# A change to a kernel

A Trainium2 kernel in raw Bass. Each change is traced through the code before it is run; then its result is given, and at the end why.

## The inputs

From the reference program:

~~~python
kernel_name = 'mk_gnn_resnorm_d1_gnn_r8_062f89'
_drawn_inputs = setup_inputs
def setup_inputs(seed: int=0):
    np.random.seed(seed)
    _w = jnp.asarray
    def _rec_inputs():
        import jax
        import jax.numpy as jnp
        _gk = jax.random.key(seed)
        x = -0.0003713 + 1 * jax.random.normal(jax.random.fold_in(_gk, 1), (12500, 256), jnp.float32)
        src = jax.random.randint(jax.random.fold_in(_gk, 2), (200000,), 0, 12500, jnp.int32)
        dst = jax.random.randint(jax.random.fold_in(_gk, 3), (200000,), 0, 12500, jnp.int32)
        _o = jnp.argsort(dst, stable=True)
        src = src[_o]
        dst = dst[_o]
        return (x, src, dst)
    x, src, dst = _rec_inputs()
    def _L0_gnn_setup():
        import jax, jax.numpy as jnp
        import numpy as np
        N_NODES = 6250
        N_EDGES = 50000
        D_IN = 256
        EMBED = 256
        HEADS = 8
        HEAD_DIM = EMBED // HEADS
        def mish(x):
            return x * jnp.tanh(jax.nn.softplus(x))
        key = jax.random.key(seed)
        ks = jax.random.split(key, 8)
        nodes = jax.random.normal(ks[0], (N_NODES, D_IN), dtype=jnp.float32)
        senders = jax.random.randint(ks[1], (N_EDGES,), 0, N_NODES, dtype=jnp.int32)
        receivers = jax.random.randint(ks[2], (N_EDGES,), 0, N_NODES, dtype=jnp.int32)
        s = 1.0 / np.sqrt(D_IN)
        Wi = jax.random.normal(ks[3], (D_IN, HEADS, HEAD_DIM), dtype=jnp.float32) * s
        bi = jnp.zeros((HEADS, HEAD_DIM), dtype=jnp.float32)
        Wj = jax.random.normal(ks[4], (D_IN, HEADS, HEAD_DIM), dtype=jnp.float32) * s
        bj = jnp.zeros((HEADS, HEAD_DIM), dtype=jnp.float32)
        a_w = jax.random.normal(ks[5], (HEAD_DIM,), dtype=jnp.float32) / np.sqrt(HEAD_DIM)
        a_b = jnp.zeros((), dtype=jnp.float32)
        return {'nodes': nodes, 'senders': senders, 'receivers': receivers, 'Wi': Wi, 'bi': bi, 'Wj': Wj, 'bj': bj, 'a_w': a_w, 'a_b': a_b}
    _L0_gnn_all = _L0_gnn_setup()
    _L0_gnn_in = {k: v for k, v in _L0_gnn_all.items() if k in ('Wi', 'bi', 'Wj', 'bj', 'a_w', 'a_b')}
    del _L0_gnn_all
    return {'x': x, 'src': src, 'dst': dst, 'L0_gnn_Wi': _L0_gnn_in['Wi'], 'L0_gnn_bi': _L0_gnn_in['bi'], 'L0_gnn_Wj': _L0_gnn_in['Wj'], 'L0_gnn_bj': _L0_gnn_in['bj'], 'L0_gnn_a_w': _L0_gnn_in['a_w'], 'L0_gnn_a_b': _L0_gnn_in['a_b']}
def setup_inputs(seed=0):
    import zlib
    import numpy as np
    out = dict(_drawn_inputs(seed))
    spreads = {'L0_gnn_bi': (0.0, 0.1), 'L0_gnn_bj': (0.0, 0.735)}
    factors = {}
    for name, (base, spread) in spreads.items():
        noise = np.random.default_rng([zlib.crc32(name.encode()), seed]).standard_normal(out[name].shape)
        drawn = base * np.exp(spread * noise) if base else spread * noise
        out[name] = jnp.asarray(drawn.astype(out[name].dtype))
    for name, factor in factors.items():
        out[name] = (out[name] * factor).astype(out[name].dtype)
    return out
~~~

## The kernel

This version passes the check below. Parts that the changes do not touch are left out, as marked.

~~~python
from contextlib import ExitStack
import concourse.bass as bass
from concourse import mybir
F32 = mybir.dt.float32
F32R = mybir.dt.float32r
I32 = mybir.dt.int32
ALU = mybir.AluOpType
ACT = mybir.ActivationFunctionType
P = 128
D = 256
HEADS = 8
HD = D // HEADS
TILES = 18
GROUP = 3
GROUPS = TILES // GROUP
COLS = GROUP * P
BLOCK_EDGES = TILES * P
FRAME = TILES + 2
ROW = D + HEADS
XBUFS = 4
BATCH = 3
BIG = 1.0e30
STEP = 2.0 ** 90
NO_NODE = 1 << 14
E_MAX = 1.0e9
EPS = 1e-5
class Block_:
    def __init__(self, u, c, blocks, least=0):
        self.u, self.c, self.blocks, self.least = u, c, blocks, least
        self.fixed = isinstance(u, int)
    def shift(self, d):
        return Block_(self.u, self.c + d, self.blocks, self.least)
    @property
    def exists(self):
        if not self.fixed:
            assert self.c >= -3 * self.least
            return True
        return 0 <= 3 * self.u + self.c < self.blocks
    @property
    def is_last(self):
        return self.fixed and 3 * self.u + self.c == self.blocks - 1
    @property
    def buf(self):
        return self.c % 3
    @property
    def index(self):
        return self.u * 3 + self.c
    def count(self, per_block, more=0):
        return self.u * (3 * per_block) + (self.c * per_block + more)
    def uses(self, per_use):
        return self.u * per_use + (self.c // 3 + 1) * per_use
    def positive(self, per_block, more=0):
        return (3 * self.least + self.c) * per_block + more > 0
def behind(i, g, lag):
    s = g - lag
    return i.shift(s // GROUPS), s % GROUPS
def gnn_program(nc, x, src, dst, wi, bi, wj, bj, aw, ab, out):
    n_nodes, n_edges = x.shape[0], src.shape[0]
    blocks = -(-n_nodes // P)
# ... lines 60 to 63 left out
    s_dram = nc.dram_tensor("sent_rows", [blocks * P, D], F32).ap()
    r_dram = nc.dram_tensor("received_rows", [blocks * P, 2 * D], F32).ap()
    srcp = nc.dram_tensor("src_padded", [n_edges + BLOCK_EDGES], I32).ap()
    dstp = nc.dram_tensor("dst_padded", [edge_tiles * P + BLOCK_EDGES], I32).ap()
    state = nc.dram_tensor("node_states", [(blocks + 1) * P, ROW + HEADS], F32).ap()
    ptr_dram = nc.dram_tensor("row_starts", [bounds], I32).ap()
    ctx = ExitStack()
    with ctx:
        def sb(name, shape, dt=F32):
            return ctx.enter_context(nc.sbuf_tensor(name, shape, dt))
        def sem(name):
            return ctx.enter_context(nc.semaphore(name))
        ident = sb("ident", [P, P])
        node_col = sb("node_col", [P, P])
        w_sb = sb("w_sb", [P, 2, 2 * D])
        bias = sb("bias", [P, 2 * D])
# ... lines 80 to 87 left out
        bound_i = sb("bound_i", [P, 1], I32)
        bound = sb("bound", [P, 1])
        before = sb("before", [P, edge_tiles])
        n_tiles_before = sb("n_tiles_before", [P, 1])
        at_tile = sb("at_tile", [P, 1])
        at_tile_i = sb("at_tile_i", [P, 1], I32)
        edge_row = sb("edge_row", [P, P], I32)
        before_row = sb("before_row", [P, P])
        n_before = sb("n_before", [P, 1])
        starts_i = sb("starts_i", [P, 1], I32)
        starts = sb("starts", [1, bounds], I32)
        xt = sb("xt", [P, XBUFS, D])
        xT = sb("xT", [P, 2, 2, P])
        sr = sb("sr", [P, XBUFS, 2 * D])
        rhl = sb("rhl", [P, XBUFS, 2, D], F32R)
        src_i = sb("src_i", [P, 3, TILES], I32)
        dst_i = sb("dst_i", [P, 3, TILES], I32)
        s_buf = sb("s_buf", [P, 3, TILES, ROW])
        r_buf = sb("r_buf", [P, 3, 2, D], F32R)
        nbase = sb("nbase", [P, 3])
        dl = sb("dl", [P, 3, TILES])
        dlb = sb("dlb", [P, 3, TILES])
        sel = sb("sel", [P, 3, TILES, P])
        selT = sb("selT", [P, 2, COLS], F32R)
        e_buf = sb("e_buf", [P, 2, 2, COLS])
# ... lines 113 to 119 left out
        penf = sb("penf", [HEADS, 2, P])
        penb = sb("penb", [HEADS, 2, P])
        tf = sb("tf", [HEADS, P])
        tb = sb("tb", [HEADS, P])
        carry = sb("carry", [HEADS, 2, P])
# ... lines 125 to 137 left out
        rs1 = sb("rs1", [P, 1])
        y_buf = sb("y_buf", [P, 3, D])
        drops = sb("drops", [P, 1])
        unfit = sb("unfit", [1, 4])
        runs = sb("runs", [1, blocks])
        plan = sb("plan", [1, 1], I32)
        aw_row = sb("aw_row", [P, HD])
        g_src = sb("g_src", [P, 1], I32)
        g_dst = sb("g_dst", [P, 1], I32)
        g_node = sb("g_node", [P, 1], I32)
        g_row = sb("g_row", [P, 1], I32)
        g_dstf = sb("g_dstf", [P, 1])
        g_sp = sb("g_sp", [P, ROW])
        g_r = sb("g_r", [P, 2 * D])
        g_old = sb("g_old", [P, ROW + HEADS])
        g_new = sb("g_new", [P, ROW + HEADS])
        g_like = sb("g_like", [P, P])
        g_pen = sb("g_pen", [P, P])
        g_logit0 = sb("g_logit0", [P, HEADS])
        g_logit = sb("g_logit", [P, HEADS])
        g_max = sb("g_max", [P, HEADS])
        g_drop = sb("g_drop", [P, HEADS])
        g_args = sb("g_args", [P, 2, HEADS])
        g_fade = sb("g_fade", [P, HEADS])
        h_flat = h_buf[:, :, :, :].rearrange("p a b c -> p (a b c)")
        g_z, g_e, g_h = (h_flat[:, n * D:(n + 1) * D] for n in range(3))
        g_masked = e_buf[:, :, :, :].rearrange("p a b c -> p (a b c)")[:, 0:HEADS * P].rearrange(
            "p (h e) -> p h e", e=P)
        sel_flat = sel[:, :, :, :].rearrange("p a b c -> p (a b c)")
        edge_here = sel_flat[:, 0:edge_tiles].bitcast(I32)
        edge_next = sel_flat[:, edge_tiles:2 * edge_tiles].bitcast(I32)
        above = sel_flat[:, 2 * edge_tiles:3 * edge_tiles]
        z_ps = ctx.enter_context(nc.psum_tensor("z_ps", [P, 2, 2, 512], F32))
        pm = ctx.enter_context(nc.psum_tensor("pm", [P, 4, 512], F32))
        selT_ps = pm[:, 0, 0:COLS]
        acc_ps = pm[:, 1, 0:ROW]
        lt_ps = pm[0:32 * GROUP, 2, 0:P]
        misc = pm[:, 3, :]
        edge_first_ps = misc[0:HEADS, 0:2 * P]
# ... lines 177 to 181 left out
        def frame_flat(t, k):
            return t[:, k].rearrange("p h f -> p (h f)")
        s_const = sem("s_const")
# ... lines 185 to 187 left out
        s_pool_const = sem("s_pool_const")
        s_dve_const = sem("s_dve_const")
        s_firsts_f = sem("s_firsts_f")
        s_bc = sem("s_bc")
        s_at = sem("s_at")
        s_edge_row = sem("s_edge_row")
        s_starts_i = sem("s_starts_i")
        s_starts_d = sem("s_starts_d")
        s_starts = sem("s_starts")
        s_setup = sem("s_setup")
        s_xt = [sem(f"s_xt{a}") for a in range(XBUFS)]
        s_xtr = sem("s_xtr")
        s_xT = sem("s_xT")
        s_proj = sem("s_proj")
        s_sr = sem("s_sr")
        s_rhi = sem("s_rhi")
        s_rlo = sem("s_rlo")
        s_s_out = [sem(f"s_s_out{a}") for a in range(XBUFS)]
        s_r_out = [sem(f"s_r_out{a}") for a in range(XBUFS)]
        src_in = [sem(f"src_in{k}") for k in range(3)]
        dst_in = [sem(f"dst_in{k}") for k in range(3)]
        r_in = [sem(f"r_in{k}") for k in range(3)]
        x_in = [sem(f"x_in{k}") for k in range(3)]
        gathered = [[sem(f"gathered{k}_{g}") for g in range(GROUPS)] for k in range(3)]
        y_out = sem("y_out")
# ... lines 213 to 231 left out
        pens_done = sem("pens_done")
        scan_done = sem("scan_done")
        scan_tr = sem("scan_tr")
        tscan_done = sem("tscan_done")
        carry_done = sem("carry_done")
# ... lines 237 to 285 left out
        block = ctx.enter_context(nc.Block())
        def iterations(eng, body, first=-1, last=None, peeled=1):
            last = blocks + 3 if last is None else last
            turns = max((blocks - 2) // 3, peeled)
            for c in range(first, min(3 * peeled, last + 1)):
                body(Block_(0, c, blocks))
            if turns > peeled:
                with eng.Fori(peeled, turns) as u:
                    for c in range(3):
                        body(Block_(u, c, blocks, peeled))
            for c in range(3 * turns, last + 1):
                body(Block_(0, c, blocks))
        def projected_tiles(eng, body):
            turns = (blocks - 1) // XBUFS
            for a in range(XBUFS):
                body(0, a)
            if turns > 1:
                with eng.Fori(1, turns) as v:
                    for a in range(XBUFS):
                        body(v, a)
            for a in range(blocks - XBUFS * turns):
                body(turns, a)
        def past(v, a, n):
            return (XBUFS * v + a if isinstance(v, int) else XBUFS + a) >= n
        def stored(a):
            return 16 * -(-(blocks - a) // XBUFS)
        @block.sync
        def _(sp):
            sp.dma_start(firsts_i[0:1, :], dst.rearrange("(a e) -> a e", a=1)[:, 0:n_edges:P],
                         allow_slow_non_contiguous=True).then_inc(s_first, 16)
            for k in range(2):
                sp.dma_start(w_sb[:, k, 0:D], wi[k * P:(k + 1) * P, :]).then_inc(s_const, 16)
                sp.dma_start(w_sb[:, k, D:2 * D], wj[k * P:(k + 1) * P, :]).then_inc(s_const, 16)
            sp.dma_start(bias[:, 0:D], bi.broadcast_to([P, D])).then_inc(s_const, 16)
            sp.dma_start(bias[:, D:2 * D], bj.broadcast_to([P, D])).then_inc(s_const, 16)
            for g in range(P // HD):
                sp.dma_start(aw_sb[g * HD:(g + 1) * HD, :], aw).then_inc(s_const, 16)
            sp.dma_start(ab_sb[:, :], ab.broadcast_to([P, 1])).then_inc(s_const, 16)
            sp.dma_start(aw_row[:, :], aw.rearrange("c a -> a c").broadcast_to([P, HD])).then_inc(s_const, 16)
            sp.dma_start(srcp[0:n_edges], src).then_inc(s_pad, 16)
            sp.dma_start(dstp[0:n_edges], dst).then_inc(s_pad, 16)
# ... lines 327 to 332 left out
            def load_rows(v, a):
                rows = last_rows if isinstance(v, int) and XBUFS * v + a == blocks - 1 else P
                if past(v, a, XBUFS):
                    sp.wait_ge(s_xtr, v * XBUFS + (a - XBUFS + 1))
                    sp.sem_inc(sp_passed, 1)
                sp.dma_start(xt[0:rows, a, :], x[bass.ds(v * (XBUFS * P) + a * P, rows), :]).then_inc(s_xt[a], 16)
            def store_r(v, a):
                sp.wait_ge(s_rlo, v * XBUFS + (a + 1))
                sp.sem_inc(sp_passed, 1)
                sp.dma_start(r_dram[bass.ds(v * (XBUFS * P) + a * P, P), :],
                             rhl[:, a].bitcast(F32).rearrange("p a b -> p (a b)")).then_inc(s_r_out[a], 16)
            def project(v, a):
                load_rows(v, a)
                if past(v, a, XBUFS):
                    store_r(v - 1, a)
# ... lines 348 to 382 left out
                def load_x(i):
                    old, k = i.shift(-3), i.buf
                    rows = last_rows if i.is_last else P
                    first_row = i.count(P)
                    if old.exists:
                        sp.wait_ge(yx_done, old.count(1, 1))
                        sp.sem_inc(sp_passed, 1)
                    sp.dma_start(x_buf[0:rows, k, :], x[bass.ds(first_row, rows), :]).then_inc(x_in[k], 16)
                def store_y(b):
                    rows = last_rows if b.is_last else P
                    first_row = b.count(P)
                    sp.wait_ge(y_done, b.count(1, 1))
                    sp.sem_inc(sp_passed, 1)
                    sp.dma_start(out[bass.ds(first_row, rows), :], y_buf[0:rows, b.buf, :]).then_inc(y_out, 16)
                    sp.wait_ge(y_out, b.count(16, 16))
                    sp.sem_inc(y_free, 1)
# ... lines 399 to 401 left out
                def body(i):
                    if i.shift(2).exists:
                        load(i.shift(2))
                    if i.exists:
                        load_x(i)
                    if i.shift(-4).exists:
                        store_y(i.shift(-4))
# ... lines 409 to 421 left out
                def finish(b, rows):
                    sp.dma_start(g_old[:, :], state[bass.ds(b * P, P), :]).then_inc(g_rows_in, 16)
                    sp.dma_start(x_buf[0:rows, 0, :], x[bass.ds(b * P, rows), :]).then_inc(g_rows_in, 16)
                    sp.wait_ge(y_done, b + 1)
                    sp.sem_inc(sp_passed, 1)
                    sp.dma_start(out[bass.ds(b * P, rows), :], y_buf[0:rows, 0, :]).then_inc(y_out, 16)
                    sp.wait_ge(y_out, b * 16 + 16)
                    sp.sem_inc(sp_passed, 1)
# ... lines 430 to 439 left out
        def _(pool):
# ... lines 441 to 460 left out
            def store_s(v, a):
                pool.wait_ge(s_sr, v * XBUFS + (a + 1))
                pool.sem_inc(pool_passed, 1)
                pool.dma_start(s_dram[bass.ds(v * (XBUFS * P) + a * P, P), :],
                               sr[:, a, 0:D]).then_inc(s_s_out[a], 16)
# ... lines 466 to 468 left out
            def refine(before):
                def step(n):
                    pool.wait_ge(newton, before * 5 + n)
                    pool.sem_inc(pool_passed, 1)
                pool.wait_ge(rs0_done, before + 1)
                pool.sem_inc(pool_passed, 1)
                pool.tensor_scalar(nt[:, 0:1], mv[:, 1:2], EPS, None, ALU.add).then_inc(newton, 1)
                step(1)
                pool.tensor_tensor(nt[:, 1:2], nt[:, 0:1], rs0[:, :], ALU.mult).then_inc(newton, 1)
                step(2)
                pool.tensor_tensor(nt[:, 2:3], nt[:, 1:2], rs0[:, :], ALU.mult).then_inc(newton, 1)
                step(3)
                pool.tensor_scalar(nt[:, 3:4], nt[:, 2:3], -0.5, 1.5, ALU.mult, ALU.add).then_inc(newton, 1)
                step(4)
                pool.tensor_tensor(rs1[:, :], nt[:, 3:4], rs0[:, :], ALU.mult).then_inc(newton, 1)
            def blocks_path():
                def gather(j, g):
                    k, old = j.buf, j.shift(-3)
                    if old.exists:
                        pool.wait_ge(out_done, old.count(GROUPS, g + 1))
                        pool.sem_inc(pool_passed, 1)
                    for t in range(GROUP * g, GROUP * (g + 1)):
                        pool.indirect_dma_start(
                            out=s_buf[:, k, t, 0:D], out_offset=None, in_=s_dram,
                            in_offset=bass.IndirectOffsetOnAxis(ap=src_i[:, k, t:t + 1], axis=0),
                        ).then_inc(gathered[k][g], 16)
                def penalties(b):
                    pool.wait_ge(ends_done, b.count(1, 1))
                    pool.sem_inc(pool_passed, 1)
                    if b.positive(1):
                        pool.wait_ge(carry_done, b.count(1))
                        pool.sem_inc(pool_passed, 1)
                    pool.tensor_tensor(penf[:, :, 1:P], dts[:, 1:2, 0:P - 1].broadcast_to([HEADS, 2, P - 1]),
                                       dts[:, ::-1, 1:P], ALU.subtract)
                    pool.tensor_tensor(penb[:, :, 0:P - 1], dts[:, :, 0:P - 1],
                                       dts[:, 0:1, 1:P].broadcast_to([HEADS, 2, P - 1]),
                                       ALU.subtract).then_inc(pens_done, 1)
                def body(j):
                    if j.exists:
                        pool.wait_ge(src_in[j.buf], j.uses(16))
                        pool.sem_inc(pool_passed, 1)
                    for g in range(GROUPS):
                        if j.exists:
                            gather(j, g)
                        if g == 1 and j.shift(-2).exists:
                            penalties(j.shift(-2))
                        b = j.shift(-4)
                        if g == 3 and b.exists:
                            refine(b.count(1))
# ... lines 518 to 537 left out
                    pool.sem_inc(g_tile_over, 1)
                with pool.Fori(0, blocks) as b:
                    refine(b)
            pool.wait_ge(s_plan, 1)
            plan_now = pool.value_load(plan[0:1, 0:1], min_val=0, max_val=1)
            with pool.If(plan_now == 0):
                blocks_path()
            with pool.Else():
                tiles_path()
        @block.scalar
        def _(act):
            act.preload_act_table_set("natural_log_exp_and_others")
            def project(v, a):
                act.wait_ge(s_xtr, v * XBUFS + (a + 1))
                if past(v, a, 2):
                    act.wait_ge(s_proj, v * XBUFS + (a - 1))
                act.activation(xT[:, a % 2].rearrange("p k n -> p (k n)"), z_ps[:, a % 2, 0, 0:2 * P],
                               ACT.Copy).then_inc(s_xT, 1)
                if past(v, a, 1):
                    split_hi(v, a - 1)
            def split_hi(v, a):
                act.wait_ge(s_sr, v * XBUFS + (a + 1))
                if past(v, a, XBUFS):
                    act.wait_ge(s_r_out[a % XBUFS], (v + a // XBUFS) * 16)
                act.activation(rhl[:, a % XBUFS, 0, :], sr[:, a % XBUFS, D:2 * D], ACT.Copy).then_inc(s_rhi, 1)
            projected_tiles(act, project)
            split_hi(0, blocks - 1)
            def blocks_path():
                def slot(i, g):
                    par = g % 2
                    if i.exists:
                        act.wait_ge(z_done, i.count(GROUPS, g + 1))
                        act.activation(e_buf[:, par], z_ps[:, par, :, 0:COLS], ACT.Exp).then_inc(exp_done, 1)
                    j, h = behind(i, g, 1)
                    if j.exists:
# ... lines 573 to 576 left out
                    if i.exists:
                        act.wait_ge(cut_done, i.count(GROUPS, g + 1))
                        act.activation(e_buf[:, par], e_buf[:, par], ACT.Square, bias=1.0).then_inc(sq_done, 1)
                    b = i.shift(-1)
                    if g == GROUPS - 1 and b.exists:
# ... lines 582 to 585 left out
                    if j.exists:
                        act.wait_ge(selT_tr, j.count(GROUPS, h + 1))
                        act.activation(selT[:, par, :], selT_ps, ACT.Copy).then_inc(selT_done, 1)
                    j, h = behind(i, g, 3)
                    if j.exists and h % BATCH == BATCH - 1:
# ... lines 591 to 593 left out
                        act.activation(
                            logit[:, j.buf, :, first:first + BATCH * GROUP].rearrange("p h (v t) -> p t v h", t=GROUP),
                            ltt_ps.rearrange("p (t q) -> p t q", t=GROUP)[:, :, 0:BATCH * HEADS].rearrange(
                                "p t (v h) -> p t v h", h=HEADS),
                            ACT.Identity, bias=ab_sb[:, 0:1]).then_inc(logit_done, 1)
                    b = i.shift(-1)
                    if b.exists and g == 1:
                        act.wait_ge(ends_tr, b.count(1, 1))
                        if b.positive(1):
                            act.wait_ge(pens_done, b.count(1))
                        act.activation(dts[:, :, :].rearrange("h a p -> h (a p)"), edge_first_ps,
                                       ACT.Copy).then_inc(ends_done, 1)
                    j, h = behind(i, g, 2)
                    if j.exists and h % BATCH == BATCH - 1:
                        w = h // BATCH
                        act.wait_ge(score_done, j.count(GROUPS, h + 1))
                        if j.positive(2, w):
                            act.wait_ge(ltt_done, j.count(2, w))
                        act.activation(lts[:, :], lt_ps, ACT.Copy).then_inc(lt_done, 1)
                    b = i.shift(-3)
                    if g == 2 and b.exists:
                        act.wait_ge(mv_done, b.count(1, 1))
                        act.activation(lnv[:, :], mv[:, 1:2], ACT.Ln, bias=eps_sb[:, 0:1]).then_inc(lnv_done, 1)
                    if i.exists:
                        act.wait_ge(sq_done, i.count(GROUPS, g + 1))
                        act.activation(e_buf[:, par], e_buf[:, par], ACT.Ln, bias=1.0).then_inc(ln_done, 1)
                    if g == 2 and b.exists:
                        act.wait_ge(lnv_done, b.count(1, 1))
                        act.activation(rs0[:, :], lnv[:, :], ACT.Exp, scale=-0.5).then_inc(rs0_done, 1)
                def body(i):
                    for g in range(GROUPS):
                        slot(i, g)
                iterations(act, body)
            def tiles_path():
                with act.Fori(0, edge_tiles) as t:
                    act.wait_ge(g_z_done, t + 1)
                    act.activation(g_e, g_z, ACT.Exp).then_inc(g_e_done, 1)
                    act.wait_ge(g_cut_done, t + 1)
                    act.activation(g_e, g_e, ACT.Square, bias=1.0).then_inc(g_q_step, 1)
                    act.wait_ge(g_q_step, t * 2 + 1)
                    act.activation(g_e, g_e, ACT.Ln, bias=1.0).then_inc(g_q_step, 1)
                    act.wait_ge(g_q_step, t * 2 + 2)
                    act.activation(g_e, g_e, ACT.Exp, scale=-1.0).then_inc(g_r_done, 1)
# ... lines 637 to 639 left out
                def finish(b):
                    act.wait_ge(mv_done, b + 1)
                    act.activation(lnv[:, :], mv[:, 1:2], ACT.Ln, bias=eps_sb[:, 0:1]).then_inc(lnv_done, 1)
                    act.wait_ge(lnv_done, b + 1)
                    act.activation(rs0[:, :], lnv[:, :], ACT.Exp, scale=-0.5).then_inc(rs0_done, 1)
# ... lines 645 to 650 left out
            with act.Else():
                tiles_path()
        @block.tensor
        def _(pe):
            pe.wait_ge(s_pool_const, 5)
            pe.wait_ge(s_firsts_f, 1)
            for c in range(0, edge_tiles, 512):
                m = min(512, edge_tiles - c)
                last = pe.matmul(pm[:, c // 512, 0:m], ones_row[0:1, :], firsts[0:1, c:c + m],
                                 start=True, stop=True)
            last.then_inc(s_bc, 1)
            def product(v, a):
                pe.wait_ge(s_xT, v * XBUFS + (a + 1))
                if past(v, a, 2):
                    pe.wait_ge(s_sr, v * XBUFS + (a - 1))
                for k in range(2):
                    last = pe.matmul(z_ps[:, a % 2, 1, :], xT[:, a % 2, k, :], w_sb[:, k, :], start=k == 0, stop=k == 1)
                last.then_inc(s_proj, 1)
            def project(v, a):
                pe.wait_ge(s_xt[a], v * 16 + 16)
                if past(v, a, 2):
                    pe.wait_ge(s_xT, v * XBUFS + (a - 1))
                for k in range(2):
                    last = pe.transpose(z_ps[:, a % 2, 0, k * P:(k + 1) * P], xt[:, a, k * P:(k + 1) * P], ident[:, :])
                last.then_inc(s_xtr, 1)
                if past(v, a, 1):
                    product(v, a - 1)
            pe.wait_ge(s_const, 16 * (8 + P // HD))
            projected_tiles(pe, project)
            product(0, blocks - 1)
            pe.wait_ge(s_setup, 1)
            pe.wait_ge(s_sr, blocks)
            pe.wait_ge(s_drops, 1)
            pe.matmul(pm[0:1, 3, 0:P], drops[:, 0:1], ident[:, :], start=True, stop=True).then_inc(s_drops_row, 1)
            def blocks_path():
                def slot(i, g):
                    par = g % 2
                    if i.exists:
                        k = i.buf
                        pe.wait_ge(selT_done, i.count(GROUPS, g + 1))
# ... lines 691 to 743 left out
                    if b.exists and g == 3:
                        pe.wait_ge(scan_done, b.count(1, 1))
                        pe.transpose(edge_first_ps[:, 0:P], fwd[:, :, TILES], ident[:, :])
                        pe.transpose(edge_first_ps[:, P:2 * P], bwd[:, :, 1], ident[:, :]).then_inc(scan_tr, 1)
                    if b.exists and g == 4:
                        pe.wait_ge(carry_done, b.count(1, 1))
                        for n in range(2):
                            last = pe.matmul(carry_ps[:, n * HEADS:(n + 1) * HEADS], carry[:, n, :],
# ... lines 752 to 754 left out
                    if j.exists:
# ... lines 756 to 761 left out
                        last.then_inc(out_done, 1)
                def body(i):
                    for g in range(GROUPS):
                        slot(i, g)
                iterations(pe, body)
            def tiles_path():
                with pe.Fori(0, edge_tiles) as t:
                    pe.wait_ge(g_index, t + 1)
                    pe.matmul(g_dst_ps, g_dstf[:, 0:1].broadcast_to([P, P]), ident[:, :],
                              start=True, stop=True).then_inc(g_dst_all, 1)
                    pe.wait_ge(g_logit_done, t + 1)
                    for h in range(HEADS):
                        last = pe.matmul(g_logit_ps[:, h // 4, (h % 4) * P:(h % 4 + 1) * P],
                                         g_logit[:, h:h + 1].broadcast_to([P, P]), ident[:, :], start=True, stop=True)
                    last.then_inc(g_logit_all, 1)
                    pe.wait_ge(g_msg_done, t + 1)
                    pe.matmul(g_sum_ps, g_like[:, :], g_sp[:, :], start=True, stop=True).then_inc(g_sum_done, 1)
            pe.wait_ge(s_plan, 1)
            plan_now = pe.value_load(plan[0:1, 0:1], min_val=0, max_val=1)
# ... lines 781 to 785 left out
        def _(dve):
            dve.memset(score_w[:, :, :, :], 0.0).then_inc(s_dve_const, 1)
            dve.memset(pen[:, :, :], 0.0).then_inc(s_dve_const, 1)
            dve.memset(eps_sb[:, :], EPS).then_inc(s_dve_const, 1)
            dve.memset(carry[:, :, :], -BIG).then_inc(s_dve_const, 1)
            dve.memset(penf[:, :, :], 0.0).then_inc(s_dve_const, 1)
            dve.memset(penb[:, :, :], 0.0).then_inc(s_dve_const, 1)
            for k in range(3):
                dve.memset(nbase[:, k:k + 1], -float(P * k)).then_inc(s_dve_const, 1)
# ... lines 795 to 806 left out
            dve.wait_ge(s_firsts_f, 3)
            dve.reduce_sum(n_tiles_before[:, :], before[:, :], mybir.AxisListType.X).then_inc(s_firsts_f, 1)
            dve.wait_ge(s_firsts_f, 4)
            dve.tensor_scalar(at_tile[:, :], n_tiles_before[:, :], -1.0, 0.0, ALU.add, ALU.max).then_inc(s_firsts_f, 1)
            dve.wait_ge(s_firsts_f, 5)
            dve.tensor_copy(at_tile_i[:, :], at_tile[:, :]).then_inc(s_at, 1)
# ... lines 813 to 820 left out
            dve.reduce_sum(n_before[0:bounds, :], before_row[0:bounds, :], mybir.AxisListType.X).then_inc(s_firsts_f, 1)
            dve.wait_ge(s_firsts_f, 7)
            dve.scalar_tensor_tensor(starts_i[0:bounds, :], at_tile[0:bounds, :], float(P), n_before[0:bounds, :],
                                     ALU.mult, ALU.add).then_inc(s_starts_i, 1)
            dve.wait_ge(s_const, 16 * (8 + P // HD))
            for hf in range(2):
                for q in range(P // HD):
                    for v in range(BATCH):
                        at = v * HEADS + hf * (P // HD) + q
                        last = dve.tensor_scalar(score_w[q * HD:(q + 1) * HD, v, hf, at:at + 1],
                                                 aw_sb[q * HD:(q + 1) * HD, :], -2.0, None, ALU.mult)
            last.then_inc(s_setup, 1)
            def project(v, a):
                dve.wait_ge(s_proj, v * XBUFS + (a + 1))
                if past(v, a, XBUFS):
                    dve.wait_ge(s_s_out[a], v * 16)
                dve.tensor_tensor(sr[:, a, :], z_ps[:, a % 2, 1, :], bias[:, :], ALU.add).then_inc(s_sr, 1)
                if past(v, a, 1):
                    split_lo(v, a - 1)
            def split_lo(v, a):
                dve.wait_ge(s_rhi, v * XBUFS + (a + 1))
                dve.tensor_tensor(rhl[:, a % XBUFS, 1, :], sr[:, a % XBUFS, D:2 * D],
                                  rhl[:, a % XBUFS, 0, :].bitcast(F32), ALU.subtract).then_inc(s_rlo, 1)
            projected_tiles(dve, project)
            split_lo(0, blocks - 1)
            def scale_rows(k, before):
                dve.wait_ge(newton, before * 5 + 5)
                dve.tensor_scalar(y_buf[:, k, :], yx[:, :], mv[:, 0:1], rs1[:, 0:1], ALU.subtract,
                                  ALU.mult).then_inc(y_done, 1)
            def blocks_path():
                def prep(j, part):
                    k = j.buf
                    if part == 0:
                        dve.wait_ge(dst_in[k], j.uses(16))
                        dve.tensor_scalar(dl[:, k, :], dst_i[:, k, :], nbase[:, k:k + 1], None,
                                          ALU.add).then_inc(prep_step, 1)
                        dve.memset(logit[:, k, :, 0:FRAME:FRAME - 1], -BIG)
                    elif part == 1:
                        dve.wait_ge(prep_step, j.count(3, 1))
                        dve.tensor_scalar(dlb[:, k, :], dl[:, k, :], STEP, None, ALU.mult).then_inc(prep_step, 1)
                        dve.tensor_scalar(nbase[:, k:k + 1], nbase[:, k:k + 1], -3.0 * P, None,
                                          ALU.add).then_inc(prep_step, 1)
                    else:
                        dve.wait_ge(prep_step, j.count(3, 3))
                        dve.tensor_tensor(
                            pen[:, k, 0:HEADS * FRAME].rearrange("p (h f) -> p h f", f=FRAME)[:, :, 2:TILES + 1],
                            dlb[:, k, None, 0:TILES - 1].broadcast_to([P, HEADS, TILES - 1]),
                            dlb[:, k, None, 1:TILES].broadcast_to([P, HEADS, TILES - 1]),
                            ALU.subtract).then_inc(prepped, 1)
                def scans(k):
                    dve.tensor_tensor_scan(fwd[:, :, :].rearrange("p h f -> p (h f)"), pen[:, k, 0:HEADS * FRAME],
                                           frame_flat(logit, k), -BIG, ALU.add, ALU.max)
                    return dve.tensor_tensor_scan(bwd[:, :, :].rearrange("p h f -> p (h f)")[:, ::-1],
                                                  pen[:, k, 1:HEADS * FRAME + 1][:, ::-1],
                                                  frame_flat(logit, k)[:, ::-1], -BIG, ALU.add, ALU.max)
                def slot(i, g):
# ... lines 877 to 890 left out
                    if g == 1 and third.exists:
                        dve.wait_ge(yx_done, third.count(1, 1))
                        dve.bn_stats(stats[:, :], yx[:, :]).then_inc(stats_done, 1)
                    if g == 0 and coming.exists:
                        prep(coming, 0)
                    if g == 0 and i.shift(-4).exists:
                        dve.wait_ge(y_free, i.shift(-4).count(1, 1))
                        scale_rows(i.shift(-4).buf, i.shift(-4).count(1))
                    if g == 4 and before.exists:
                        dve.wait_ge(carry_tr, before.count(1, 1))
                        dve.tensor_copy(logit[:, before.buf, :, 0:FRAME:FRAME - 1].rearrange("p h a -> p a h"),
                                        carry_ps.rearrange("p (a h) -> p a h", a=2)).then_inc(carry_in, 1)
                    j, h = behind(i, g, -5)
                    if j.exists:
                        old = j.shift(-3)
                        dve.wait_ge(prep_step, j.count(3, 1))
                        if old.exists:
                            dve.wait_ge(out_done, old.count(GROUPS, h + 1))
                        dve.tensor_tensor(
                            sel[:, j.buf, GROUP * h:GROUP * (h + 1), :],
                            node_col[:, None, :].broadcast_to([P, GROUP, P]),
                            dl[:, j.buf, GROUP * h:GROUP * (h + 1), None].broadcast_to([P, GROUP, P]),
                            ALU.is_equal).then_inc(sel_done, 1)
                    if g == 1 and coming.exists:
                        prep(coming, 1)
                    if before.exists and g == 2:
                        dve.wait_ge(logit_done, before.count(2, 2))
                        scans(before.buf).then_inc(scan_done, 1)
                    if before.exists and g == 3:
                        dve.wait_ge(scan_tr, before.count(1, 1))
                        dve.wait_ge(pens_done, before.count(1, 1))
                        dve.tensor_tensor_scan(tf[:, :], penf[:, 0, :], edge_first_ps[:, 0:P], -BIG, ALU.add, ALU.max)
                        dve.tensor_tensor_scan(tb[:, ::-1], penb[:, 0, ::-1], edge_first_ps[:, P:2 * P][:, ::-1], -BIG,
                                               ALU.add, ALU.max).then_inc(tscan_done, 1)
                    if before.exists and g == 4:
                        dve.wait_ge(carry_in, before.count(1, 1))
                        scans(before.buf).then_inc(rescan_done, 1)
                    b = i.shift(-2)
                    if g == GROUPS - 1 and b.exists:
                        dve.wait_ge(out_done, b.count(GROUPS, GROUPS))
                        dve.tensor_scalar(den[:, :], acc_ps[:, D:ROW], 1e-30, None, ALU.max).then_inc(den_done, 1)
                    j, h = behind(i, g, 11)
                    if j.exists:
                        dve.wait_ge(p_done, j.count(1, 1))
                        rows = s_buf[:, j.buf, GROUP * h:GROUP * (h + 1), :]
                        sent = rows[:, :, 0:D].rearrange("p j (h c) -> p j h c", h=HEADS)
                        dve.tensor_tensor(sent, sent, rows[:, :, D:ROW][:, :, :, None].broadcast_to([P, GROUP, HEADS, HD]),
                                          ALU.mult).then_inc(msg_done, 1)
                    if before.exists and g == 3:
                        dve.wait_ge(tscan_done, before.count(1, 1))
                        dve.tensor_tensor(carry[:, 0, 1:P], tf[:, 0:P - 1], penf[:, 1, 1:P], ALU.add)
                        dve.tensor_tensor(carry[:, 1, 0:P - 1], tb[:, 1:P], penb[:, 1, 0:P - 1],
                                          ALU.add).then_inc(carry_done, 1)
                    if before.exists and g == 4:
                        dve.wait_ge(rescan_done, before.count(1, 1))
                        dve.tensor_tensor(top[:, :, :], fwd[:, :, 1:TILES + 1], bwd[:, :, 1:TILES + 1],
                                          ALU.max).then_inc(top_done, 1)
                    if g == 1 and coming.exists:
                        prep(coming, 2)
                    if g == 0 and third.exists:
                        dve.wait_ge(acc_read, third.count(1, 1))
                        dve.wait_ge(x_in[third.buf], third.uses(16))
                        if third.positive(1):
                            dve.wait_ge(y_done, third.count(1))
                        dve.tensor_tensor(yx[:, :], y[:, :], x_buf[:, third.buf, :], ALU.add).then_inc(yx_done, 1)
                    if g == GROUPS - 1 and b.exists:
                        dve.wait_ge(den_done, b.count(1, 1))
                        dve.reciprocal(rden[:, :], den[:, :]).then_inc(rden_done, 1)
                        dve.wait_ge(rden_done, b.count(1, 1))
                        dve.tensor_tensor(y[:, :].rearrange("p (h c) -> p h c", h=HEADS),
                                          acc_ps[:, 0:D].rearrange("p (h c) -> p h c", h=HEADS),
                                          rden[:, :, None].broadcast_to([P, HEADS, HD]), ALU.mult).then_inc(acc_read, 1)
                    if before.exists and g == 4:
                        dve.wait_ge(top_done, before.count(1, 1))
                        dve.tensor_tensor(diff[:, :, :], logit[:, before.buf, :, 1:TILES + 1], top[:, :, :],
                                          ALU.subtract).then_inc(diff_done, 1)
                    if g == 1 and third.exists:
                        dve.wait_ge(stats_done, third.count(1, 1))
                        dve.sem_inc(dve_passed, 1)
                        dve.bn_aggr(mv[:, :], stats[:, :]).then_inc(mv_done, 1)
                def body(i):
                    for g in range(GROUPS):
                        slot(i, g)
                iterations(dve, body, last=blocks + 4, peeled=2)
            def tiles_path():
                dve.memset(g_old[:, 0:ROW], 0.0)
                dve.memset(g_old[:, ROW:ROW + HEADS], -BIG).then_inc(g_first_made, 1)
                with dve.Fori(0, edge_tiles) as t:
                    def step(n):
                        dve.wait_ge(g_step, t * 11 + n)
# ... lines 981 to 984 left out
                    dve.wait_ge(g_gathered, t * 48 + 48)
                    dve.tensor_tensor(g_h, g_r[:, 0:D], g_r[:, D:2 * D], ALU.add).then_inc(g_step, 1)
                    step(1)
                    dve.tensor_tensor(g_z, g_h, g_sp[:, 0:D], ALU.add).then_inc(g_z_done, 1)
                    dve.wait_ge(g_dst_all, t + 1)
                    dve.tensor_scalar(g_like[:, :], g_dst_ps, g_dstf[:, 0:1], None, ALU.is_equal).then_inc(g_step, 1)
                    step(2)
                    dve.tensor_scalar(g_pen[:, :], g_like[:, :], -1.0, BIG, ALU.add, ALU.mult).then_inc(g_step, 1)
                    dve.wait_ge(g_e_done, t + 1)
                    dve.tensor_scalar(g_e, g_e, E_MAX, None, ALU.min).then_inc(g_cut_done, 1)
                    dve.wait_ge(g_r_done, t + 1)
                    dve.scalar_tensor_tensor(g_h, g_e, 0.5, g_z, ALU.subtract, ALU.mult).then_inc(g_step, 1)
                    step(4)
                    by_head = g_h.rearrange("p (h c) -> p h c", h=HEADS)
# ... lines 999 to 1003 left out
                    dve.tensor_scalar(g_logit[:, :], g_logit0[:, :], -2.0, ab_sb[:, 0:1], ALU.mult,
                                      ALU.add).then_inc(g_logit_done, 1)
                    dve.wait_ge(g_logit_all, t + 1)
                    step(3)
# ... lines 1008 to 1016 left out
                    new_max = g_new[:, ROW:ROW + HEADS]
                    dve.tensor_tensor(new_max, g_max[:, :], old_max, ALU.max).then_inc(g_step, 1)
                    step(9)
                    dve.tensor_tensor(g_drop[:, :], old_max, new_max, ALU.subtract).then_inc(g_step, 1)
# ... lines 1021 to 1071 left out
_INS = ['x', 'src', 'dst', 'L0_gnn_Wi', 'L0_gnn_bi', 'L0_gnn_Wj', 'L0_gnn_bj', 'L0_gnn_a_w', 'L0_gnn_a_b']
_SHAPES = {'L0_gnn_Wi': (D, D), 'L0_gnn_bi': (1, D), 'L0_gnn_Wj': (D, D), 'L0_gnn_bj': (1, D),
           'L0_gnn_a_w': (HD, 1), 'L0_gnn_a_b': (1, 1)}
def kernel(**inputs):
# ... lines 1076 to 1081 left out
    for name in _INS:
# ... lines 1083 to 1085 left out
        args.append(nc.dram_tensor(f"in_{name}_dram", a.shape, _mybir.dt.from_np(a.dtype), kind="ExternalInput").ap())
    shape = arrays["in_x_dram"].shape
    args.append(nc.dram_tensor("out_0_dram", shape, F32, kind="ExternalOutput").ap())
# ... lines 1089 to 1092 left out
~~~

## The check

Each version is built for the chip and then run in the instruction-level simulator with its race detector on. The run must end, and the outputs must be finite and agree with the reference within bounds. A version can fail by a data race, a semaphore race, a deadlock, NaN or inf, wrong values, a read of memory that it has not written, or a refusal by the build. The simulator fills memory that was never written with NaN and refuses most reads of bytes that still belong to an earlier tile.

## Change 1, to the kernel above

~~~diff
--- before.py
+++ after.py
@@ -97,7 +97,8 @@
         starts_i = sb("starts_i", [P, 1], I32)
         starts = sb("starts", [1, bounds], I32)
         xt = sb("xt", [P, XBUFS, D])
-        xT = sb("xT", [P, 2, 2, P])
+        w_part = sb("w_part", [P, 2, 2, 2 * D], F32R)
+        xT_part = sb("xT_part", [P, 2, 2, 2, P], F32R)
         sr = sb("sr", [P, XBUFS, 2 * D])
         rhl = sb("rhl", [P, XBUFS, 2, D], F32R)
         src_i = sb("src_i", [P, 3, TILES], I32)
@@ -147,10 +148,6 @@
         g_node = sb("g_node", [P, 1], I32)
         g_row = sb("g_row", [P, 1], I32)
         g_dstf = sb("g_dstf", [P, 1])
-        g_sp = sb("g_sp", [P, ROW])
-        g_r = sb("g_r", [P, 2 * D])
-        g_old = sb("g_old", [P, ROW + HEADS])
-        g_new = sb("g_new", [P, ROW + HEADS])
         g_like = sb("g_like", [P, P])
         g_pen = sb("g_pen", [P, P])
         g_logit0 = sb("g_logit0", [P, HEADS])
@@ -159,6 +156,11 @@
         g_drop = sb("g_drop", [P, HEADS])
         g_args = sb("g_args", [P, 2, HEADS])
         g_fade = sb("g_fade", [P, HEADS])
+        s_flat = s_buf[:, :, :, :].rearrange("p a b c -> p (a b c)")
+        g_sp = s_flat[:, 0:ROW]
+        g_r = s_flat[:, 2 * D:4 * D]
+        g_old = s_flat[:, 4 * D:4 * D + ROW + HEADS]
+        g_new = s_flat[:, 6 * D:6 * D + ROW + HEADS]
         h_flat = h_buf[:, :, :, :].rearrange("p a b c -> p (a b c)")
         g_z, g_e, g_h = (h_flat[:, n * D:(n + 1) * D] for n in range(3))
         g_masked = e_buf[:, :, :, :].rearrange("p a b c -> p (a b c)")[:, 0:HEADS * P].rearrange(
@@ -197,7 +199,10 @@
         s_setup = sem("s_setup")
         s_xt = [sem(f"s_xt{a}") for a in range(XBUFS)]
         s_xtr = sem("s_xtr")
-        s_xT = sem("s_xT")
+        s_whi = sem("s_whi")
+        s_wlo = sem("s_wlo")
+        s_xhi = sem("s_xhi")
+        s_xlo = sem("s_xlo")
         s_proj = sem("s_proj")
         s_sr = sem("s_sr")
         s_rhi = sem("s_rhi")
@@ -547,12 +552,14 @@
         @block.scalar
         def _(act):
             act.preload_act_table_set("natural_log_exp_and_others")
+            act.wait_ge(s_const, 16 * (8 + P // HD))
+            act.activation(w_part[:, 0], w_sb[:, :, :], ACT.Copy).then_inc(s_whi, 1)
             def project(v, a):
                 act.wait_ge(s_xtr, v * XBUFS + (a + 1))
                 if past(v, a, 2):
                     act.wait_ge(s_proj, v * XBUFS + (a - 1))
-                act.activation(xT[:, a % 2].rearrange("p k n -> p (k n)"), z_ps[:, a % 2, 0, 0:2 * P],
-                               ACT.Copy).then_inc(s_xT, 1)
+                act.activation(xT_part[:, a % 2, 0].rearrange("p k n -> p (k n)"), z_ps[:, a % 2, 0, 0:2 * P],
+                               ACT.Copy).then_inc(s_xhi, 1)
                 if past(v, a, 1):
                     split_hi(v, a - 1)
             def split_hi(v, a):
@@ -660,22 +667,24 @@
                                  start=True, stop=True)
             last.then_inc(s_bc, 1)
             def product(v, a):
-                pe.wait_ge(s_xT, v * XBUFS + (a + 1))
+                pe.wait_ge(s_xlo, v * XBUFS + (a + 1))
                 if past(v, a, 2):
                     pe.wait_ge(s_sr, v * XBUFS + (a - 1))
-                for k in range(2):
-                    last = pe.matmul(z_ps[:, a % 2, 1, :], xT[:, a % 2, k, :], w_sb[:, k, :], start=k == 0, stop=k == 1)
+                terms = [(xp, wp, k) for xp, wp in ((0, 0), (0, 1), (1, 0)) for k in range(2)]
+                for n, (xp, wp, k) in enumerate(terms):
+                    last = pe.matmul(z_ps[:, a % 2, 1, :], xT_part[:, a % 2, xp, k, :], w_part[:, wp, k, :],
+                                     start=n == 0, stop=n == len(terms) - 1)
                 last.then_inc(s_proj, 1)
             def project(v, a):
                 pe.wait_ge(s_xt[a], v * 16 + 16)
                 if past(v, a, 2):
-                    pe.wait_ge(s_xT, v * XBUFS + (a - 1))
+                    pe.wait_ge(s_xlo, v * XBUFS + (a - 1))
                 for k in range(2):
                     last = pe.transpose(z_ps[:, a % 2, 0, k * P:(k + 1) * P], xt[:, a, k * P:(k + 1) * P], ident[:, :])
                 last.then_inc(s_xtr, 1)
                 if past(v, a, 1):
                     product(v, a - 1)
-            pe.wait_ge(s_const, 16 * (8 + P // HD))
+            pe.wait_ge(s_wlo, 1)
             projected_tiles(pe, project)
             product(0, blocks - 1)
             pe.wait_ge(s_setup, 1)
@@ -830,18 +839,29 @@
                         last = dve.tensor_scalar(score_w[q * HD:(q + 1) * HD, v, hf, at:at + 1],
                                                  aw_sb[q * HD:(q + 1) * HD, :], -2.0, None, ALU.mult)
             last.then_inc(s_setup, 1)
+            dve.wait_ge(s_whi, 1)
+            dve.tensor_tensor(w_part[:, 1], w_sb[:, :, :], w_part[:, 0].bitcast(F32), ALU.subtract).then_inc(s_wlo, 1)
             def project(v, a):
+                dve.wait_ge(s_xhi, v * XBUFS + (a + 1))
+                dve.tensor_tensor(xT_part[:, a % 2, 1].rearrange("p k n -> p (k n)"), z_ps[:, a % 2, 0, 0:2 * P],
+                                  xT_part[:, a % 2, 0].rearrange("p k n -> p (k n)").bitcast(F32),
+                                  ALU.subtract).then_inc(s_xlo, 1)
+                if past(v, a, 2):
+                    split_lo(v, a - 2)
+                if past(v, a, 1):
+                    add_bias(v, a - 1)
+            def add_bias(v, a):
                 dve.wait_ge(s_proj, v * XBUFS + (a + 1))
                 if past(v, a, XBUFS):
-                    dve.wait_ge(s_s_out[a], v * 16)
-                dve.tensor_tensor(sr[:, a, :], z_ps[:, a % 2, 1, :], bias[:, :], ALU.add).then_inc(s_sr, 1)
-                if past(v, a, 1):
-                    split_lo(v, a - 1)
+                    dve.wait_ge(s_s_out[a % XBUFS], (v + a // XBUFS) * 16)
+                dve.tensor_tensor(sr[:, a % XBUFS, :], z_ps[:, a % 2, 1, :], bias[:, :], ALU.add).then_inc(s_sr, 1)
             def split_lo(v, a):
                 dve.wait_ge(s_rhi, v * XBUFS + (a + 1))
                 dve.tensor_tensor(rhl[:, a % XBUFS, 1, :], sr[:, a % XBUFS, D:2 * D],
                                   rhl[:, a % XBUFS, 0, :].bitcast(F32), ALU.subtract).then_inc(s_rlo, 1)
             projected_tiles(dve, project)
+            split_lo(0, blocks - 2)
+            add_bias(0, blocks - 1)
             split_lo(0, blocks - 1)
             def scale_rows(k, before):
                 dve.wait_ge(newton, before * 5 + 5)
@@ -900,6 +920,12 @@
                         dve.wait_ge(carry_tr, before.count(1, 1))
                         dve.tensor_copy(logit[:, before.buf, :, 0:FRAME:FRAME - 1].rearrange("p h a -> p a h"),
                                         carry_ps.rearrange("p (a h) -> p a h", a=2)).then_inc(carry_in, 1)
+                    if before.exists and g == 3:
+                        dve.wait_ge(scan_tr, before.count(1, 1))
+                        dve.wait_ge(pens_done, before.count(1, 1))
+                        dve.tensor_tensor_scan(tf[:, :], penf[:, 0, :], edge_first_ps[:, 0:P], -BIG, ALU.add, ALU.max)
+                        dve.tensor_tensor_scan(tb[:, ::-1], penb[:, 0, ::-1], edge_first_ps[:, P:2 * P][:, ::-1], -BIG,
+                                               ALU.add, ALU.max).then_inc(tscan_done, 1)
                     j, h = behind(i, g, -5)
                     if j.exists:
                         old = j.shift(-3)
@@ -917,11 +943,10 @@
                         dve.wait_ge(logit_done, before.count(2, 2))
                         scans(before.buf).then_inc(scan_done, 1)
                     if before.exists and g == 3:
-                        dve.wait_ge(scan_tr, before.count(1, 1))
-                        dve.wait_ge(pens_done, before.count(1, 1))
-                        dve.tensor_tensor_scan(tf[:, :], penf[:, 0, :], edge_first_ps[:, 0:P], -BIG, ALU.add, ALU.max)
-                        dve.tensor_tensor_scan(tb[:, ::-1], penb[:, 0, ::-1], edge_first_ps[:, P:2 * P][:, ::-1], -BIG,
-                                               ALU.add, ALU.max).then_inc(tscan_done, 1)
+                        dve.wait_ge(tscan_done, before.count(1, 1))
+                        dve.tensor_tensor(carry[:, 0, 1:P], tf[:, 0:P - 1], penf[:, 1, 1:P], ALU.add)
+                        dve.tensor_tensor(carry[:, 1, 0:P - 1], tb[:, 1:P], penb[:, 1, 0:P - 1],
+                                          ALU.add).then_inc(carry_done, 1)
                     if before.exists and g == 4:
                         dve.wait_ge(carry_in, before.count(1, 1))
                         scans(before.buf).then_inc(rescan_done, 1)
@@ -936,11 +961,6 @@
                         sent = rows[:, :, 0:D].rearrange("p j (h c) -> p j h c", h=HEADS)
                         dve.tensor_tensor(sent, sent, rows[:, :, D:ROW][:, :, :, None].broadcast_to([P, GROUP, HEADS, HD]),
                                           ALU.mult).then_inc(msg_done, 1)
-                    if before.exists and g == 3:
-                        dve.wait_ge(tscan_done, before.count(1, 1))
-                        dve.tensor_tensor(carry[:, 0, 1:P], tf[:, 0:P - 1], penf[:, 1, 1:P], ALU.add)
-                        dve.tensor_tensor(carry[:, 1, 0:P - 1], tb[:, 1:P], penb[:, 1, 0:P - 1],
-                                          ALU.add).then_inc(carry_done, 1)
                     if before.exists and g == 4:
                         dve.wait_ge(rescan_done, before.count(1, 1))
                         dve.tensor_tensor(top[:, :, :], fwd[:, :, 1:TILES + 1], bwd[:, :, 1:TILES + 1],
~~~

### Trace

1. Hunks in order.
   - `xT` is replaced by `w_part` [P,2,2,512] and `xT_part` [P,2,2,2,128], both F32R.
   - `g_sp`, `g_r`, `g_old`, `g_new` become views of `s_buf`.
   - `s_xT` is replaced by `s_whi`, `s_wlo`, `s_xhi`, `s_xlo`.
   - Scalar makes the high parts. PE forms six matmuls into `z_ps[:, a % 2, 1]`. DVE makes the low parts.
   - DVE's `add_bias` and `split_lo` run one tile later in its projection loop, and the tail gains `split_lo(0, blocks - 2)` and `add_bias(0, blocks - 1)`.
   - In DVE's slot g == 3, the tf/tb scans move ahead of `sel` and the carry sums move ahead of the message multiply.

2. Space per partition: `w_part` adds 8192 bytes and `xT_part` 4096. Removed are `xT` at 2048 and the four g tiles at (264+512+272+272)*4 = 5280. The net is +4960. The total cannot be formed because tile declarations are left out.

3. Do the g views overlap one another? The ranges are 0..264, 512..1024, 1024..1296 and 1536..1808, inside 3*18*264 = 14256 elements, and they are disjoint. `s_buf` gathers belong to `blocks_path`, the other arm of the `If`. Any set-up write to `s_buf` in left-out lines cannot be judged.

4. Operands. Each matmul has a [128,128] F32R stationary side and a [128,512] F32R moving side, and its output is 512 fp32, one 2 KiB bank. The DVE subtraction for `xT_part` has one PSUM input and one SBUF input, within the limit of one PSUM tensor input in the Trainium skill's PSUM page. Start is set only at n = 0 and the six terms form one group. The omitted lo*lo term is second order, so the values stay close to the fp32 product.

5. First reads of the weights. Scalar waits for `s_const` at 16*12 = 192; the printed constant DMAs number 4+2+4+1+1 = 12. `s_whi` then orders DVE's low part, and PE's `s_wlo` wait covers both parts. `s_setup` on DVE comes earlier and depends on no projection, so no cycle forms here.

6. Transpose bank, tile 2 on bank pair 0. PE waits `s_xlo >= 1`, so tile 0's DVE read is over, and that read followed `s_xhi`. Scalar and DVE therefore never read the bank together. For tile a generally the wait is a-1, which covers tile a-2.

7. `xT_part` reuse. Scalar writes tile a's high part after `s_proj >= a-1`, so product a-2 is complete. Product a-2 itself waited for `s_xlo >= a-1`, which covers DVE's read of the old high part. DVE's new low part follows `s_xhi`, which carries the same order. Both halves close.

8. Product bank. Product a waits `s_sr >= a-1`, so tile a-2's bias add is done. The call with a = -1 inside the loop gives `past` = (4-1 >= 2), true, so this wait is present.

9. Can the projection lock? For tile a: transpose a, high a, low a, `split_lo` a-2 (needs `s_rhi >= a-1`, from Scalar's project a-1), product a-1, bias add a-1, then high split a-1. Each needs only earlier items of this list, and loads and stores that wait for nothing later. With 12500 nodes, blocks = 98 and turns = 97//4 = 24. The loop runs v = 1..23, and the int tail does tiles 96 and 97. The end does `split_lo` 96, `add_bias` 97, `split_lo` 97, and Scalar's `split_hi` 97 waits `s_sr >= 98`, which `add_bias` 97 meets. No cycle.

10. Reuse of `sr`. Old code called the add with a in 0..3, so inside the loop `past(v, a, XBUFS)` was always 4+a >= 4, true, and `dve.wait_ge(s_s_out[a], v * 16)` was issued for every tile. Now the call is `add_bias(v, a - 1)`. What happens at a = 0 in the loop, that is `add_bias(v, -1)`? `v` is a loop register, not an int, so `past` evaluates `XBUFS + a` = 3 >= 4, false. The `s_s_out` wait is not emitted.

11. Values for that call: v = 1 is tile 3, the first use of slot 3, and needs no wait. v = 2 is tile 7, which writes `sr[:, 3, :]` over tile 3's row. Pool issued `pool.dma_start(s_dram[...], sr[:, a, 0:D]).then_inc(s_s_out[a], 16)` for tile 3 from the same slot. Likewise tiles 11, 15, and on to 91. In the int tail v = 24, a = -1 gives 95 >= 4 and the wait returns with (24-1)*16 = 368.

12. Does another wait order tile 3's store before tile 7's add? DVE's preceding bias waits are `s_s_out[0]`, `[1]`, `[2]` at 16, for stores 0, 1, 2. Even if the Pool queue finished in order, these would not reach store 3, and the DMA page of the Trainium skill denies completion order anyway. `s_rhi`, `s_rlo` and `s_proj` come from Scalar, DVE and PE. They cover the engine reads of `sr`, not Pool's DMA read. Sync's loads and `store_r` do not wait for `s_s_out` in printed lines. For tile 11, the last wait is `s_s_out[2] >= 32`, store 6, again short of store 7.

13. The same `past` shape stands in Scalar's `split_hi(v, a - 1)` with `s_r_out`. There `split_hi` 7 runs after `s_xtr >= 9`, hence after the load of tile 8, which Sync issued behind `store_r` 3 on its own queue. If the checker takes one queue's DMAs in order, that could cover Scalar's case. Pool's store of `sr` has no such load: it is issued on another queue, and no projection input passes through it. The new hole is therefore not the old one. Part of Pool's driver (466 to 468) is left out, but a wait on Pool alone would send DVE nothing it waits for here.

14. Block slots. The moved scans still wait `scan_tr` and `pens_done`; the carry sums wait `tscan_done`. `scan_done` comes from g == 2 on DVE. The `sel` it now delays is five groups ahead. PE's slot lines before the g == 3 transposes are left out, so a cycle through them cannot be fully excluded. The previous block's `carry_tr` wait at g == 4 precedes the next overwrite of `carry`.

15. Weighing: the arithmetic, banks and handshakes of the split projection hold. The fault met first is the missing `s_s_out[3]` wait for tile 7 at v = 2, a write to `sr` unordered with Pool's DMA read of tile 3. It sits in the projection, before either path. The race detector is expected to report it; the main doubt is that the store would normally be long over in time, and that the checker already tolerates the similar `rhl` shape. The forecast is a data race.

Verdict before the run: it fails with a data race (chance of passing: 25 in 100).

### Result

The version failed with a data race.

~~~text
RaceCondition: Single-core race (core 0)
WRITE(sr) without proper synchronization with prior op READ(sr) that updates s_s_out3 to 16, but this WRITE only waited on s_s_out3 >= 0. The prior op is SDMA packets on SWDGE queue 0 (qPoolDynamic) engines 0,1,2,3,4,5,6,7,8,9,10,11,12,13,14,15 (#6 on engine 0).
Prior Instruction I-757 :  PL DMACopy out=[dt.float32@sent_rows_set+98304:[[256, 128], [1, 256]]] in=[dt.float32@sr_set+1536:[[2048, 128], [1, 256]]] queue=qPoolDynamic mode=Copy oob_is_err=True cce_op=AluOpType.bypass single_packet=False ant_dge_precooked=False  update:S[s_s_out3]+=16
Current Instruction I-4870 : DVE TensorTensor wait:S[s_proj]>=R[DVE_tmp_4859] out=[dt.float32@sr_set+1536:[[2048, 128], [1, 512]]] in=[dt.float32@z_ps_set+1536:[[2048, 128], [1, 512]], dt.float32@bias_set:[[512, 128], [1, 512]]] op=AluOpType.add  update:S[s_sr]++1
~~~

## Trying a fix

Steps 10 to 12 found this fault. WRITE(sr) in I-4870 is `add_bias(v, -1)`, with `s_s_out3 >= 0` for want of a wait; I-757 is Pool's slot 3 store. Mending `past` for loop values supplies the wait and also covers `split_hi(v, -1)` from step 13.

~~~diff
--- before.py
+++ after.py
@@ -312,5 +312,5 @@
                 body(turns, a)
         def past(v, a, n):
-            return (XBUFS * v + a if isinstance(v, int) else XBUFS + a) >= n
+            return not isinstance(v, int) or XBUFS * v + a >= n
         def stored(a):
             return 16 * -(-(blocks - a) // XBUFS)
~~~

In the loop DVE now waits `s_s_out[3] >= (v - 1) * 16`: 0 for tile 3, 16 for tile 7. Scalar gains the same on `s_r_out[3]`. Other printed calls of `past` keep their answers. Each next increment follows its wait, and the awaited stores are four tiles old, so no cycle forms. Space is unchanged. The doubts are the left-out slot lines around the moved scans and a hidden second fault; neither looks likely. Chance of passing: 83 in 100.

The patched version passed the check.

The pass confirms that the slot 3 wait closes the race and that nothing hidden stopped this simulated run; a chip run was not made. The patch cures the fault and keeps the whole change. It also makes Scalar's `split_hi(v, -1)` wait for the received-row store, which the message did not call for, and no run tested that wait alone. Mending only the condition in `add_bias` would leave Scalar's `split_hi` as it was in the kernel that passed before the change.

## Why change 1 failed

The deciding rule: a slot may be rewritten only when something orders its store's read before the write. For `sr` only the wait on the store's semaphore does so. Before the change the bias add was called with a in 0..3, so inside the loop the wait was always emitted.

A chip is not protected either. No printed wait makes DVE's add for tile 7 follow Pool's store of tile 3, and the Trainium skill's DMA page gives the full completion count as the ordering a kernel has.

The trace in hindsight. The forecast was right. Steps 10 to 12 decided it, and they hold.

Step 13 left `rhl` open with "If the checker takes one queue's DMAs in order". The kernel before the change has the same absent wait in `split_hi` and passes. Protection there, likely: store 3 is issued before load 8, both span 128 rows and so use 16 engines, and on each ring load 8's write comes after store 3's read. The patched version emits that wait too.

Steps 2, 3, 13 and 14 touched left-out lines. The patched version's pass settles the doubt of step 2 for the build and that of step 14 for the simulated run only. It settles step 3's only if the run takes `tiles_path`, which is not shown. The message itself settles step 13's doubt about Pool's left-out lines.

To carry over. When a pipelined call shifts its index back inside a register loop, evaluate every "is this the first use" predicate at the lowest shifted index, here a = -1, for the loop's second trip. A test made for the first trip can drop a slot-free wait on all later ones.
